# A change to a kernel

A Trainium2 kernel in Tile for eight cores. Each change is traced through the code before it is run; then its result is given, and at the end why.

## The inputs

From the reference program:

~~~python
kernel_name = 'mk_adj_preln_d2_adj_128_77babb'
~~~

The reference program's inputs, by name, type and shape, before any split over the cores:

~~~text
x: bfloat16 [8, 2048, 128]
adj: bfloat16 [2048, 2048]
L0_gnn_Theta1: bfloat16 [640, 128]
L0_gnn_bias: bfloat16 [128]
L1_gnn_w: bfloat16 [128, 128]
L1_gnn_a_src: bfloat16 [128]
L1_gnn_a_dst: bfloat16 [128]
~~~

## The kernel

This version passes the check below.

~~~python
from concourse import mybir, bass, libnrt
A = mybir.AluOpType
AF = mybir.ActivationFunctionType
BF = mybir.dt.bfloat16
F32 = mybir.dt.float32
E = mybir.EngineType
NB = 16
EPS = 1e-5
SAFE = 13.0
def input_shard_spec():
    return {"x": (("core_a", "core_b", "hbm"), None, None)}
def route(arm, dst_rank):
    lg = arm.logical - arm.logical % 8 + dst_rank
    lg %= libnrt.TRN2_NUM_CORES_PER_NODE
    pd = libnrt.logical_to_physical_core_id(lg, arm.node_id_4, trn_type="TRN2")
    ps = arm.pa.phys
    pa = libnrt.PhysicalAddress.from_phys(pd)
    assert pd // 8 == ps // 8
    return pa, libnrt.get_dma_mask_from_physical(ps, pd)
def arrivals(arm, dst_rank):
    n = 0
    base = arm.logical - arm.logical % 8
    pd = libnrt.logical_to_physical_core_id((base + dst_rank) % 128, arm.node_id_4, trn_type="TRN2")
    for r in range(1, 8):
        ps = libnrt.logical_to_physical_core_id((base + r) % 128, arm.node_id_4, trn_type="TRN2")
        n += libnrt.get_dma_mask_from_physical(ps, pd).bit_count()
    return n
def kernel(tc, ins, outs):
    nc = tc.nc
    x, adj = ins["x"], ins["adj"]
    out = outs[0]
    pid = nc.partition_id()
    def rows(ap):
        return ap.rearrange("(c p t) f -> p c t f", c=4, t=4)
    evd = nc.dram_tensor("evd", [4, 8, 128, 512], BF)
    groups = [list(range(8))]
    with tc.sbuf_pool(name="sb", bufs=1) as sb, tc.sbuf_pool(name="wk", bufs=3) as wk, \
            tc.psum_pool(name="pp", bufs=2) as pp:
        xs = sb.tile([128, NB, 128], BF, name="xs")
        adjs = sb.tile([128, NB, 2048], BF, name="adjs")
        a = [adjs[:, k, :] for k in range(NB)]
        a2 = [adjs[:, 2 * k:2 * k + 2, :].rearrange("p a b -> p (a b)") for k in range(NB // 2)]
        th = sb.tile([128, 5, 128], BF, name="th")
        wext = sb.tile([128, 129], BF, name="wext")
        bias = sb.tile([128, 128], BF, name="bias")
        nc.vector.memset(bias[:], 0.0)
        zer = sb.tile([128, 512], BF, name="zer")
        nc.vector.memset(zer[:], 0.0)
        one0 = sb.tile([128, 128], BF, name="one0")
        nc.vector.memset(one0[:], 0.0)
        nc.vector.memset(one0[0:1, :], 1.0)
        asd = sb.tile([128, 2, 128], BF, name="asd")
        for c in range(4):
            nc.sync.dma_start(out=xs[:, 4 * c:4 * c + 4, :], in_=rows(x[0])[:, c])
        av = rows(adj)
        for k in range(NB):
            nc.sync.dma_start(out=a[k], in_=av[:, k // 4, k % 4])
            if k == 6:
                nc.sync.dma_start(out=bias[0:1, :], in_=ins["L0_gnn_bias"].rearrange("(a f) -> a f", a=1))
                nc.sync.dma_start(out=th[:], in_=ins["L0_gnn_Theta1"].rearrange("(m f) o -> f m o", m=5))
        nc.sync.dma_start(out=wext[:, 0:128], in_=ins["L1_gnn_w"][:, :])
        nc.sync.dma_start(out=asd[:, 0, :], in_=ins["L1_gnn_a_src"].rearrange("(a f) -> a f", a=1).to_broadcast([128, 128]))
        nc.sync.dma_start(out=asd[:, 1, :], in_=ins["L1_gnn_a_dst"].rearrange("(a f) -> a f", a=1).to_broadcast([128, 128]))
        idn = sb.tile([128, 128], BF, name="idn")
        nc.gpsimd.memset(idn[:], 0.0)
        nc.gpsimd.affine_select(out=idn[:], in_=idn[:], pattern=[[-1, 128]], compare_op=A.not_equal,
                                fill=1.0, base=0, channel_multiplier=1)
        mone = sb.tile([128, 1], F32, name="mone")
        nc.gpsimd.memset(mone[:], -1.0)
        epst = sb.tile([128, 1], F32, name="epst")
        nc.gpsimd.memset(epst[:], EPS)
        def layernorm(src, dst, nd):
            n = src.shape[1]
            st = wk.tile([128, 4, 6], F32, name="st")
            mv = wk.tile([128, 4, 2], F32, name="mv")
            for t in range(n):
                nc.vector.bn_stats(st[:, t, :], src[:, t, :])
                nc.vector.bn_aggr(mv[:, t, :], st[:, t, :])
            rs = wk.tile([128, 4], F32, name="rs")
            nc.scalar.activation(rs[:, 0:n], mv[:, 0:n, 1], AF.Ln, bias=epst[:])
            nc.scalar.activation(rs[:, 0:n], rs[:, 0:n], AF.Exp, scale=-0.5)
            if nd < n:
                nm = wk.tile([128, 4], F32, name="nm")
                nc.vector.scalar_tensor_tensor(nm[:, nd:n], mv[:, nd:n, 0], -1.0, rs[:, nd:n], A.mult, A.mult)
            if nd:
                tmp = wk.tile([128, 4, 128], BF, name="lnt", bufs=2)
                for t in range(nd):
                    nc.vector.tensor_scalar(tmp[:, t, :], src[:, t, :], mv[:, t, 0:1], rs[:, t:t + 1], A.subtract, A.mult)
                nc.vector.tensor_scalar(dst[:, 0:nd, :], tmp[:, 0:nd, :], 0.0, None, A.max)
            for t in range(nd, n):
                nc.scalar.activation(dst[:, t, :], src[:, t, :], AF.Relu, bias=nm[:, t:t + 1], scale=rs[:, t:t + 1])
        nc.scalar.preload_act_table_set("natural_log_exp_and_others")
        h0 = [sb.tile([128, 4, 128], BF, name=f"h0_{c}") for c in range(4)]
        h0T = [sb.tile([128, 8, 128], BF, name=f"h0T_{c}") for c in range(2)]
        with tc.manual_schedule(engines={mybir.EngineType.Activation}):
            for c in range(4):
                layernorm(xs[:, 4 * c:4 * c + 4, :], h0[c][:], 4 if c == 0 else 2)
        t24 = wk.tile([128, 128], F32, name="t24", bufs=1)
        nc.vector.tensor_tensor(t24[:], th[:, 2, :], th[:, 4, :], A.add)
        thA = sb.tile([128, 128], BF, name="thA")
        nc.vector.tensor_tensor(thA[:], th[:, 0, :], t24[:], A.subtract)
        thB = sb.tile([128, 128], BF, name="thB")
        nc.vector.tensor_tensor(thB[:], th[:, 1, :], th[:, 3, :], A.add)
        thC = sb.tile([128, 128], BF, name="thC")
        nc.vector.tensor_scalar(thC[:], t24[:], 2.0, None, A.mult)
        mB = [sb.tile([128, NB, 512], BF, name=f"mB{jc}") for jc in range(4)]
        wv = [a[k].rearrange("p (c q t) -> p c t q", c=4, t=4) for k in range(NB)]
        p1T = [sb.tile([128, 512], BF, name=f"p1T{c}") for c in range(4)]
        p1v = [p1T[c][:].rearrange("p (q t) -> p t q", t=4) for c in range(4)]
        xb = sb.tile([128, NB, 128], BF, name="xb")
        with tc.psum_pool(name="p1", bufs=1) as p1:
            acc = [p1.tile([128, 512], F32, name=f"acc{q}") for q in range(4)]
            for w in range(10):
                nc.tensor.matmul(acc[w % 4][:], lhsT=zer[:, 0:128], rhs=zer[:], start=True, stop=True)
            for k in range(NB):
                for q in range(4):
                    nc.tensor.matmul(acc[q][:], lhsT=h0[k // 4][:, k % 4, :], rhs=a[k][:, 512 * q:512 * q + 512],
                                     start=(k == 0), stop=(k == NB - 1))
                if k in (9, 10):
                    h = k - 9
                    pt = pp.tile([128, 8, 128], BF, name="pt")
                    for j in range(8):
                        nc.tensor.transpose(pt[:, j, :], h0[2 * h + j // 4][:, j % 4, :], idn[:])
                    nc.scalar.copy(h0T[h][:], pt[:])
                if k in (11, 12, 13, 14):
                    c = k - 11
                    px = pp.tile([128, 4, 128], F32, name="px", tag="pz")
                    for t in range(4):
                        nc.tensor.matmul(px[:, t, :], lhsT=h0T[c // 2][:, 4 * (c % 2) + t, :], rhs=thA[:], start=(t == 0), stop=False,
                                         skip_group_check=True)
                        nc.tensor.matmul(px[:, t, :], lhsT=one0[:], rhs=bias[:], start=False, stop=True, skip_group_check=True)
                    nc.scalar.copy(xb[:, 4 * c:4 * c + 4, :], px[:])
            ms = tc.manual_schedule(engines={E.PE, E.DVE, E.Activation, E.Pool})
            ms.__enter__()
            evac = [nc.vector.tensor_copy, nc.scalar.copy]
            Z = h0
            pz = [None] * 4
            def zB(c):
                pz[c] = pp.tile([128, 4, 128], F32, name="pz") if c < 2 else p1.tile([128, 4, 128], F32, name=f"pz{c}", tag=f"acc{c - 2}")
                for t in range(4):
                    nc.tensor.matmul(pz[c][:, t, :], lhsT=h0T[c // 2][:, 4 * (c % 2) + t, :], rhs=thB[:], start=(t == 0), stop=False,
                                     skip_group_check=True)
            def zC(c):
                for t in range(4):
                    nc.tensor.matmul(pz[c][:, t, :], lhsT=p1v[c][:, t, :], rhs=thC[:], start=False, stop=True,
                                     skip_group_check=True)
                evac[c != 2](Z[c][:], pz[c][:])
            cc_cm = tc.collective(replica_groups=groups, shared_outs=[m[:] for m in mB] + [evd[:, :, :, :]], sems=9)
            cc = cc_cm.__enter__()
            mo = [sb.tile([128, 8, 128], BF, name=f"mo{jc}") for jc in range(4)]
            own = [adjs[:, bass.ds(2 * pid + b, 1), :].rearrange("p a (c q t) -> p c t (a q)", c=4, t=4) for b in range(2)]
            def bcast(jc):
                pt = pp.tile([128, 8, 128], BF, name="pt")
                for j in range(8):
                    nc.tensor.transpose(pt[:, j, :], own[j // 4][:, jc, j % 4, :], idn[:])
                nc.vector.tensor_scalar(mo[jc][:], pt[:], 0.0, None, A.is_gt)
                cc.remote_dma_broadcast_einops(mB[jc][:].rearrange("p (r b) f -> p r (b f)", b=2), mo[jc][:].rearrange("p a b -> p (a b)"),
                                               remote_sem=cc.sems[jc], repeat="R p f -> S p R f")
            zB(0)
            zB(1)
            for q in range(4):
                evac[q % 2](p1T[q][:], acc[q][:])
            bcast(0)
            bcast(1)
            zC(0)
            zC(1)
            zB(2)
            zB(3)
            zC(2)
            zC(3)
        wa = sb.tile([128, 2], F32, name="wa")
        for q in range(2):
            tmp = wk.tile([128, 128], F32, name="wtmp", bufs=1)
            nc.vector.tensor_tensor(tmp[:], wext[:, 0:128], asd[:, q, :], A.mult)
            nc.vector.reduce_sum(wa[:, q:q + 1], tmp[:], axis=mybir.AxisListType.X)
        wsb = sb.tile([128, 128], BF, name="wsb")
        nc.vector.memset(wsb[:], 1.0)
        wsq = sb.tile([128, 4], BF, name="wsq")
        nc.vector.tensor_tensor(wsq[:, 0:2], wa[:], wa[:], A.mult)
        safe = sb.tile([128, 1], F32, name="safe")
        unsafe = sb.tile([128, 1], mybir.dt.int32, name="unsafe")
        flag = []
        def guard():
            pf = pp.tile([128, 2], F32, name="pf", tag="pt")
            nc.tensor.matmul(pf[:], lhsT=wsb[:], rhs=wsq[:, 0:2], start=True, stop=True)
            nc.vector.reduce_sum(safe[:], pf[:], axis=mybir.AxisListType.X)
            nc.vector.tensor_scalar(safe[:], safe[:], SAFE, None, A.is_le)
            nc.vector.tensor_scalar(unsafe[:], safe[:], -1.0, 1.0, A.mult, A.add)
            nc.vector.tensor_scalar(wa[:], wa[:], safe[:], None, A.mult)
            nc.vector.tensor_scalar(wext[:, 0:128], wext[:, 0:128], safe[:], None, A.mult)
            nc.vector.tensor_copy(wext[:, 128:129], wa[:, 1:2])
            nc.vector.tensor_scalar(wsb[:], wsb[:], wa[:, 0:1], None, A.mult)
            flag.append(nc.values_load(unsafe[0:1, 0:1], min_val=0, max_val=1))
        x1all = sb.tile([128, NB, 128], F32, name="x1")
        x1 = [x1all[:, 4 * c:4 * c + 4, :] for c in range(4)]
        hh = [sb.tile([128, 4, 129], BF, name=f"hh{c}") for c in range(4)]
        dq = [sb.tile([128, 4], F32, name=f"dq{c}") for c in range(4)]
        dv = [sb.tile([128, 4], F32, name=f"dv{c}") for c in range(4)]
        r = sb.tile([128, 4, 512], BF, name="r")
        h2T = [p1T[c][:].rearrange("p (a b) -> p a b", a=4) for c in range(4)]
        pzs, lns, sd = {}, {}, {}
        def hop2(g, lo, hi):
            c, h = g // 2, g % 2
            if lo == 0:
                pzs[g] = pp.tile([128, 2, 128], F32, name="pz")
            for m in range(lo, hi):
                t, k = 2 * h + m // 17, m % 17
                o = pzs[g][:, m // 17, :]
                if k < NB:
                    nc.tensor.matmul(o, lhsT=wv[k][:, c, t, :], rhs=Z[k // 4][:, k % 4, :], start=(k == 0), stop=False)
                else:
                    nc.tensor.matmul(o, lhsT=idn[:], rhs=xb[:, 4 * c + t, :], start=False, stop=True)
        def xv(g):
            return x1[g // 2][:, 2 * (g % 2):2 * (g % 2) + 2, :]
        def post1(g):
            nc.vector.scalar_tensor_tensor(xv(g), pzs[g][:], 0.0, xs[:, 2 * g:2 * g + 2, :], A.max, A.add)
            st = wk.tile([128, 4, 6], F32, name="st")
            mv = wk.tile([128, 4, 2], F32, name="mv")
            for t in range(2):
                nc.vector.bn_stats(st[:, t, :], xv(g)[:, t, :])
            for t in range(2):
                nc.vector.bn_aggr(mv[:, t, :], st[:, t, :])
            rs = wk.tile([128, 4], F32, name="rs")
            lns[g] = mv, rs
        def post1b(g):
            mv, rs = lns[g]
            nc.scalar.activation(rs[:, 0:2], mv[:, 0:2, 1], AF.Ln, bias=epst[:])
            nc.scalar.activation(rs[:, 0:2], rs[:, 0:2], AF.Exp, scale=-0.5)
        def post2(g):
            mv, rs = lns[g]
            nm = wk.tile([128, 4], F32, name="nm")
            nc.vector.scalar_tensor_tensor(nm[:, 0:2], mv[:, 0:2, 0], -1.0, rs[:, 0:2], A.mult, A.mult)
            h2 = wk.tile([128, 2, 128], BF, name="h2", bufs=3)
            for t in range(2):
                nc.scalar.activation(h2[:, t, :], xv(g)[:, t, :], AF.Relu, bias=nm[:, t:t + 1], scale=rs[:, t:t + 1])
            lns[g] = h2
        def post3(g):
            c, h = g // 2, g % 2
            pt = pp.tile([128, 2, 128], BF, name="pt")
            for t in range(2):
                nc.tensor.transpose(pt[:, t, :], lns[g][:, t, :], idn[:])
            nc.scalar.copy(h2T[c][:, 2 * h:2 * h + 2, :], pt[:])
        def post4(g):
            c, h = g // 2, g % 2
            b = slice(2 * h, 2 * h + 2)
            ps = pp.tile([128, 258], F32, name="ps", tag="pt")
            for t in range(2):
                nc.tensor.matmul(ps[:, 256 + t:257 + t], lhsT=h2T[c][:, 2 * h + t, :], rhs=wext[:, 128:129], start=True, stop=True)
            nc.tensor.matmul(ps[:, 0:256], lhsT=wsb[:], rhs=h2T[c][:, b, :].rearrange("p a b -> p (a b)"), start=True, stop=True)
            ph = pp.tile([128, 2, 128], F32, name="ph", tag="pt")
            for t in range(2):
                nc.tensor.matmul(ph[:, t, :], lhsT=h2T[c][:, 2 * h + t, :], rhs=wext[:, 0:128], start=True, stop=True)
            nc.scalar.activation(dq[c][:, b], ps[:, 256:258], AF.Exp, scale=0.8)
            nc.scalar.activation(r[:, c, 256 * h:256 * h + 256], ps[:, 0:256], AF.Exp, scale=0.8)
            nc.scalar.activation(dv[c][:, b], ps[:, 256:258], AF.Exp, scale=0.2)
            sd[g] = ph
        def post5(g, act=False):
            c, h = g // 2, g % 2
            for t in range(2):
                o, v = hh[c][:, 2 * h + t, 0:128], dv[c][:, 2 * h + t:2 * h + t + 1]
                if act or t == 1:
                    nc.scalar.activation(o, sd[g][:, t, :], AF.Copy, scale=v)
                else:
                    nc.vector.tensor_scalar(o, sd[g][:, t, :], v, None, A.mult)
            nc.scalar.copy(hh[c][:, 2 * h:2 * h + 2, 128], dv[c][:, 2 * h:2 * h + 2])
        spare = []
        def ts(jc, ics, b0=0, b1=4, h=None):
            ni = len(ics)
            if h is None:
                if spare:
                    tt = spare.pop()
                elif ni == 2:
                    tt = wk.tile([128, 4096], BF, name="tw", bufs=1)[:]
                else:
                    tt = wk.tile([128, 2048], BF, name="tt", bufs=3)[:]
                tt = tt[:, 0:2048 * ni].rearrange("p (i j b) -> p i j b", i=4 * ni, j=4)
                h = {"tt": tt}
                for n, ic in enumerate(ics):
                    h[ic] = mB[jc][:, 4 * ic:4 * ic + 4, :].rearrange("p i (j b) -> p i j b", j=4), tt[:, 4 * n:4 * n + 4]
            rr = r[:, ics[0]:ics[-1] + 1, :].rearrange("p a (i b) -> p (a i) b", b=128)
            for t in range(b0, b1):
                nc.vector.tensor_scalar(h["tt"][:, :, t, :], rr, dq[jc][:, t:t + 1], 1.0, A.mult, A.max)
            return h
        zed = {}
        def zs(jc, ics, b0=0, b1=4, h=None):
            h = ts(jc, ics, 0, 0) if h is None else h
            for t in range(b0, b1):
                nc.scalar.activation(h["tt"][:, :, t, :], r[:, ics[0]:ics[-1] + 1, :].rearrange("p a (i b) -> p (a i) b", b=128),
                                     AF.Relu, scale=dq[jc][:, t:t + 1], bias=mone[:])
            for ic in ics:
                zed[jc, ic] = h[ic][1]
            return h
        def tm(h, ic, eng=None, b=slice(0, 4), z=False, i=slice(0, 4)):
            m, w = h[ic][0][:, i, b], h[ic][1][:, i, b]
            (eng or nc.vector).tensor_tensor(w if z else m, m, w, A.mult)
        def P(jc, jb, ic, ib):
            return mB[jc][:, 4 * ic + ib, 128 * jb:128 * jb + 128]
        pg = {}
        done = {}
        def gat(ic, jcs, p2, half=(0, 1)):
            if ic not in pg:
                pool, tag = [(p2, "pg0"), (p2, "pg1"), (pp, "pz"), (pp, "pt")][ic]
                pg[ic] = [pool.tile([128, 2, 129], F32, name=f"pg{ic}_{h}", tag=tag) for h in range(2)]
                done[ic] = [0, 0]
            for jc in jcs:
                jc, z = jc if isinstance(jc, tuple) else (jc, False)
                for h in half:
                    done[ic][h] += 1
                for jb in range(4):
                    for t in range(4):
                        if t // 2 in half:
                            n = done[ic][t // 2]
                            nc.tensor.matmul(pg[ic][t // 2][:, t % 2, :], lhsT=zed[jc, ic][:, t, jb, :] if z else P(jc, jb, ic, t),
                                             rhs=hh[jc][:, jb, :], start=(n == 1 and jb == 0 and t % 2 == 0),
                                             stop=(n == (4 if ic < 2 else 6) and jb == 3), skip_group_check=True)
        res = {}
        tmps = {}
        def fin1(ic):
            tmps[ic] = wk.tile([128, 4, 128], F32, name="fint", bufs=1)
            rc = wk.tile([128, 4], F32, name="rc")
            for h in range(2):
                nc.vector.reciprocal(rc[:, 2 * h:2 * h + 2], pg[ic][h][:, :, 128])
                for t in range(2):
                    b = 2 * h + t
                    nc.scalar.activation(tmps[ic][:, b, :], pg[ic][h][:, t, 0:128], AF.Copy, scale=rc[:, b:b + 1])
        def slow():
            wide = a2
            d, e = [wide[k].bitcast(F32) for k in range(2)]
            ng, ar = wide[2][:, 0:2048], wide[2][:, 2048:4096]
            hs = wide[3][:, 0:2048].rearrange("p (k f) -> p k f", f=128)
            pe = wide[3][:, 2048:4096]
            pT = wide[4][:, 0:2048].rearrange("p (k f) -> p k f", f=128)
            w0, wr, ones = [wide[4][:, 2048 + 128 * n:2176 + 128 * n] for n in range(3)]
            aa = wide[4][:, 2432:2688].rearrange("p (q f) -> p q f", q=2)
            ws = wide[4][:, 2688:2689]
            v2 = wide[4][:, 2816:4096].bitcast(F32)
            tmp, wv2, sc, mx = v2[:, 0:128], v2[:, 128:130], v2[:, 130:130 + NB], v2[:, 150:152]
            nc.sync.dma_start(out=w0, in_=ins["L1_gnn_w"][:, :])
            for q, n in enumerate(["L1_gnn_a_src", "L1_gnn_a_dst"]):
                nc.sync.dma_start(out=aa[:, q, :], in_=ins[n].rearrange("(a f) -> a f", a=1).to_broadcast([128, 128]))
                nc.vector.tensor_tensor(tmp, w0, aa[:, q, :], A.mult)
                nc.vector.reduce_sum(wv2[:, q:q + 1], tmp, axis=mybir.AxisListType.X)
            nc.vector.tensor_copy(ws, wv2[:, 0:1])
            nc.vector.memset(ones, 1.0)
            nc.vector.tensor_scalar(wr, ones, wv2[:, 1:2], None, A.mult)
            for c in range(4):
                p = pp.tile([128, 4, 128], F32, name="pd", tag="pt")
                nc.tensor.matmul(p[:].rearrange("p a b -> p (a b)"), lhsT=wr, rhs=h2T[c][:, :, :].rearrange("p a b -> p (a b)"), start=True, stop=True)
                nc.vector.tensor_copy(d.rearrange("p (c q t) -> p c t q", c=4, t=4)[:, c], p[:])
                p = pp.tile([128, 4, 128], F32, name="pd", tag="pt")
                for t in range(4):
                    nc.tensor.matmul(p[:, t, :], lhsT=h2T[c][:, t, :], rhs=w0, start=True, stop=True)
                nc.vector.tensor_copy(hs[:, 4 * c:4 * c + 4, :], p[:])
            pv = pe.rearrange("p (c q t) -> p c t q", c=4, t=4)
            p = pp.tile([128, NB], F32, name="pc", tag="pt")
            for k in range(NB):
                nc.tensor.matmul(p[:, k:k + 1], lhsT=h2T[k // 4][:, k % 4, :], rhs=ws, start=(k == 0), stop=True, skip_group_check=True)
            nc.vector.tensor_copy(sc[:, 0:NB], p[:])
            with tc.For_i(0, NB) as k:
                nc.sync.dma_start(out=ar, in_=adj.rearrange("(s t) w -> s t w", t=4)[bass.ds((k // 4) * 128, 128), bass.ds(k % 4, 1), :]
                                  .rearrange("s a w -> s (a w)"))
                nc.vector.tensor_scalar(e, d, sc[:, bass.ds(k, 1)], None, A.add)
                nc.vector.scalar_tensor_tensor(e, e, 0.2, e, A.mult, A.max)
                nc.vector.tensor_scalar(ng, ar, 0.0, -1e38, A.is_le, A.mult)
                nc.vector.tensor_tensor(e, e, ng, A.add)
                nc.vector.reduce_max(mx[:, 0:1], e, axis=mybir.AxisListType.X)
                nc.vector.tensor_scalar(mx[:, 0:1], mx[:, 0:1], -1.0, None, A.mult)
                nc.scalar.activation(pe, e, AF.Exp, bias=mx[:, 0:1])
                nc.vector.reduce_sum(mx[:, 1:2], pe, axis=mybir.AxisListType.X)
                nc.vector.reciprocal(mx[:, 1:2], mx[:, 1:2])
                for b in range(2):
                    p = pp.tile([128, 8, 128], BF, name="pq", tag="pt")
                    for j in range(8):
                        nc.tensor.transpose(p[:, j, :], pv[:, 2 * b + j // 4, j % 4, :], idn[:])
                    nc.vector.tensor_copy(pT[:, 8 * b:8 * b + 8, :], p[:])
                p = pp.tile([128, 128], F32, name="po", tag="pt")
                for j in range(NB):
                    nc.tensor.matmul(p[:], lhsT=pT[:, j, :], rhs=hs[:, j, :], start=(j == 0), stop=(j == NB - 1))
                xk = x1all[:, bass.ds(k, 1), :].rearrange("p a f -> p (a f)")
                nc.vector.scalar_tensor_tensor(xk, p[:], mx[:, 1:2], xk, A.mult, A.add)
        def fin2(ic, eng=None):
            res[ic] = wk.tile([128, 4, 128], BF, name="res", bufs=4)
            (eng or nc.vector).tensor_tensor(res[ic][:], tmps[ic][:], x1[ic][:], A.add)
        def fin(ic, h):
            if ic not in res:
                res[ic] = wk.tile([128, 4, 128], BF, name="res", bufs=4)
            rc = wk.tile([128, 4], F32, name="rc")
            nc.vector.reciprocal(rc[:, 0:2], pg[ic][h][:, :, 128])
            for t in range(2):
                b = 2 * h + t
                nc.vector.scalar_tensor_tensor(res[ic][:, b, :], pg[ic][h][:, t, 0:128], rc[:, t:t + 1],
                                               x1[ic][:, b, :], A.mult, A.add)
        ov = out[:, :, :].rearrange("r (c p t) f -> c r p (t f)", c=4, t=4)
        def send(ic, lo=0, hi=4, sem=None):
            sem = cc.sems[4 + ic if sem is None else sem]
            lo, hi = 128 * lo, 128 * hi
            src = res[ic][:].rearrange("p a b -> p (a b)")[:, lo:hi]
            for arm in tc.SwitchCoreId([E.Pool], n=256):
                if arm.logical % 8:
                    pa, mask_ = route(arm, 0)
                    cc.remote_dma(evd[ic, arm.logical % 8, :, lo:hi], src, remote_sem=sem, pid=pa.pnc, routing_id=pa.rid,
                                  dma_engine_mask=mask_)
                else:
                    cc.wait_inc(sem, arrivals(arm, 0), acquire=[evd[ic, 1:8, :, lo:hi]])
            nc.sync.dma_start(out=ov[ic][0][:, lo:hi], in_=src, cond=pid == 0)
            nc.sync.dma_start(out=ov[ic][1:8, :, lo:hi], in_=evd[ic, 1:8, :, lo:hi], cond=pid == 0)
        with tc.psum_pool(name="p2", bufs=2) as p2:
            PL = nc.gpsimd
            hop2(0, 0, 8)
            bcast(2)
            hop2(0, 8, 17)
            bcast(3)
            hop2(0, 17, 30)
            guard()
            hop2(0, 30, 34)
            H = {}
            def tsq(key, jc, ics, j0, j1):
                for t in range(j0, j1):
                    def f(t=t):
                        H[key] = ts(jc, ics, t, t + 1, H.get(key))
                    yield f
            def arrive(jc):
                return 0, 0, lambda: cc.wait_inc(cc.sems[jc], 16, acquire=[mB[jc][:]])
            queue = [(.26, 1, f) for f in tsq("00", 0, [0], 0, 4)]
            queue += [arrive(0), (0, 1, lambda: tm(H["00"], 0, PL))]
            queue += [(.26, 2, f) for f in tsq("10", 1, [0], 0, 2)]
            queue += [arrive(1), (0, 2, lambda: tm(H["10"], 0, PL, slice(0, 2)))]
            queue += [(.26, 3, f) for f in tsq("10", 1, [0], 2, 4)]
            queue += [(0, 3, lambda: tm(H["10"], 0, PL, slice(2, 4)))]
            queue += [(.26, 3, f) for f in tsq("01", 0, [1], 0, 4)]
            queue += [(0, 3, lambda: tm(H["01"], 1, PL))]
            queue += [(.26, 3, f) for f in tsq("11", 1, [1], 0, 4)]
            queue += [(.57, 3, lambda b=b: tm(H["11"], 1, b=slice(b, b + 2))) for b in (0, 2)]
            queue += [(.4, 4, f) for f in tsq("2", 2, [0, 1], 0, 2)]
            queue += [(.4, 5, f) for f in tsq("2", 2, [0, 1], 2, 4)]
            queue += [arrive(2), (0, 5, lambda: tm(H["2"], 1, PL))]
            queue += [(.57, 5, lambda b=b: tm(H["2"], 0, b=slice(b, b + 2))) for b in (0, 2)]
            def work(budget, half):
                while queue and queue[0][1] <= half and budget >= queue[0][0] - .05:
                    c, _, f = queue.pop(0)
                    f()
                    budget -= c
            for g in range(7):
                post1(g)
                if g > 0:
                    work(.6, g - 2)
                    hop2(g + 1, 0, 10)
                    post3(g - 1)
                    post1b(g)
                    hop2(g + 1, 10, 20)
                    post4(g - 1)
                    post2(g)
                    work(.35, g - 2)
                    post5(g - 1)
                    hop2(g + 1, 20, 34)
                    if g < 6:
                        work(.6, g - 1)
                else:
                    post1b(g)
                    post2(g)
                    hop2(g + 1, 0, 34)
            post1(7)
            spare.extend(a2)
            gat(0, [0], p2)
            post3(6)
            post1b(7)
            post4(6)
            post2(7)
            gat(2, [0], p2)
            post3(7)
            work(9, 5)
            post4(7)
            gat(1, [0], p2)
            cc.wait_inc(cc.sems[3], 16, acquire=[mB[3][:]])
            post5(6, True)
            post5(7, True)
            gat(0, [1], p2)
            gat(2, [2], p2)
            gat(0, [2], p2)
            T3 = ts(3, [0, 1])
            T0 = zs(0, [2, 3])
            tm(T3, 0)
            gat(0, [3], p2)
            tm(T3, 1)
            with tc.If(flag[0], preferred_fallthrough_block=True):
                slow()
            gat(1, [1], p2)
            T1 = ts(1, [2, 3])
            fin1(0)
            tm(T0, 2, PL, slice(0, 2), z=True)
            gat(1, [2, 3], p2)
            fin2(0)
            send(0)
            T2 = zs(2, [2, 3], 0, 2)
            tm(T0, 2, PL, slice(2, 4), z=True)
            tm(T1, 2)
            fin1(1)
            zs(2, [2, 3], 2, 4, T2)
            gat(3, [0, 2], p2)
            T4 = ts(3, [2, 3])
            fin2(1)
            send(1)
            tm(T0, 3, PL, slice(0, 2), z=True)
            tm(T0, 3, PL, slice(2, 4), z=True)
            gat(2, [1, (0, True)], p2)
            tm(T4, 2)
            gat(2, [3], p2)
            tm(T2, 2, z=True)
            gat(2, [(2, True)], p2)
            tm(T1, 3)
            fin1(2)
            gat(3, [1, (0, True)], p2)
            fin2(2, PL)
            send(2)
            tm(T4, 3)
            gat(3, [3], p2)
            tm(T2, 3, i=slice(0, 2), z=True)
            gat(3, [(2, True)], p2, (0,))
            tm(T2, 3, i=slice(2, 4), z=True)
            gat(3, [(2, True)], p2, (1,))
            fin(3, 0)
            send(3, 0, 2)
            fin(3, 1)
            send(3, 2, 4, 8)
        ms.__exit__(None, None, None)
        cc_cm.__exit__(None, None, None)
~~~

## The check

Each version is built for the chip and then run in the instruction-level simulator with its race detector on. The run must end, and the outputs must be finite and agree with the reference within bounds. A version can fail by a data race, a semaphore race, a deadlock, NaN or inf, wrong values, a read of memory that it has not written, or a refusal by the build. The simulator fills memory that was never written with NaN and refuses most reads of bytes that still belong to an earlier tile. Tile gives a tile its slot at its first write; tiles of one tag take their slots in the order in which the code first writes them, while other ready work may be reordered; a deadlock over slots is found when the kernel is built.

## Change 1, to the kernel above

~~~diff
--- before.py
+++ after.py
@@ -83,7 +83,7 @@
                 nm = wk.tile([128, 4], F32, name="nm")
                 nc.vector.scalar_tensor_tensor(nm[:, nd:n], mv[:, nd:n, 0], -1.0, rs[:, nd:n], A.mult, A.mult)
             if nd:
-                tmp = wk.tile([128, 4, 128], BF, name="lnt", bufs=2)
+                tmp = wk.tile([128, 4, 128], BF, name="lnt", bufs=1)
                 for t in range(nd):
                     nc.vector.tensor_scalar(tmp[:, t, :], src[:, t, :], mv[:, t, 0:1], rs[:, t:t + 1], A.subtract, A.mult)
                 nc.vector.tensor_scalar(dst[:, 0:nd, :], tmp[:, 0:nd, :], 0.0, None, A.max)
@@ -145,16 +145,18 @@
                     nc.tensor.matmul(pz[c][:, t, :], lhsT=p1v[c][:, t, :], rhs=thC[:], start=False, stop=True,
                                      skip_group_check=True)
                 evac[c != 2](Z[c][:], pz[c][:])
-            cc_cm = tc.collective(replica_groups=groups, shared_outs=[m[:] for m in mB] + [evd[:, :, :, :]], sems=9)
+            moa = sb.tile([128, 4, 8, 128], BF, name="mo")
+            evs = sb.tile([128, 8, 512], BF, name="evs")
+            mo = [moa[:, jc] for jc in range(4)]
+            cc_cm = tc.collective(replica_groups=groups, shared_outs=[m[:] for m in mB] + [evd[:, :, :, :], evs[:]], sems=9)
             cc = cc_cm.__enter__()
-            mo = [sb.tile([128, 8, 128], BF, name=f"mo{jc}") for jc in range(4)]
             own = [adjs[:, bass.ds(2 * pid + b, 1), :].rearrange("p a (c q t) -> p c t (a q)", c=4, t=4) for b in range(2)]
             def bcast(jc):
                 pt = pp.tile([128, 8, 128], BF, name="pt")
                 for j in range(8):
                     nc.tensor.transpose(pt[:, j, :], own[j // 4][:, jc, j % 4, :], idn[:])
-                nc.vector.tensor_scalar(mo[jc][:], pt[:], 0.0, None, A.is_gt)
-                cc.remote_dma_broadcast_einops(mB[jc][:].rearrange("p (r b) f -> p r (b f)", b=2), mo[jc][:].rearrange("p a b -> p (a b)"),
+                nc.vector.tensor_scalar(mo[jc], pt[:], 0.0, None, A.is_gt)
+                cc.remote_dma_broadcast_einops(mB[jc][:].rearrange("p (r b) f -> p r (b f)", b=2), mo[jc].rearrange("p a b -> p (a b)"),
                                                remote_sem=cc.sems[jc], repeat="R p f -> S p R f")
             zB(0)
             zB(1)
@@ -393,17 +395,19 @@
         ov = out[:, :, :].rearrange("r (c p t) f -> c r p (t f)", c=4, t=4)
         def send(ic, lo=0, hi=4, sem=None):
             sem = cc.sems[4 + ic if sem is None else sem]
+            ev = evs[:].rearrange("p r f -> r p f") if ic == 0 else evd[ic]
             lo, hi = 128 * lo, 128 * hi
             src = res[ic][:].rearrange("p a b -> p (a b)")[:, lo:hi]
             for arm in tc.SwitchCoreId([E.Pool], n=256):
                 if arm.logical % 8:
                     pa, mask_ = route(arm, 0)
-                    cc.remote_dma(evd[ic, arm.logical % 8, :, lo:hi], src, remote_sem=sem, pid=pa.pnc, routing_id=pa.rid,
+                    cc.remote_dma(ev[arm.logical % 8, :, lo:hi], src, remote_sem=sem, pid=pa.pnc, routing_id=pa.rid,
                                   dma_engine_mask=mask_)
                 else:
-                    cc.wait_inc(sem, arrivals(arm, 0), acquire=[evd[ic, 1:8, :, lo:hi]])
+                    cc.wait_inc(sem, arrivals(arm, 0), acquire=[ev[1:8, :, lo:hi] if ic else evs[:]])
             nc.sync.dma_start(out=ov[ic][0][:, lo:hi], in_=src, cond=pid == 0)
-            nc.sync.dma_start(out=ov[ic][1:8, :, lo:hi], in_=evd[ic, 1:8, :, lo:hi], cond=pid == 0)
+            o, e = (ov[ic][1:8, :, lo:hi], ev[1:8, :, lo:hi])
+            nc.sync.dma_start(out=o if ic else o.rearrange("r p f -> p r f"), in_=e if ic else e.rearrange("r p f -> p r f"), cond=pid == 0)
         with tc.psum_pool(name="p2", bufs=2) as p2:
             PL = nc.gpsimd
             hop2(0, 0, 8)
~~~

### Trace

1. The diff, hunk by hunk.
 - `layernorm`: tag `lnt` in pool `wk` goes from two slots to one (1024 bytes per partition each).
 - Collective setup: four `mo{jc}` tiles become one tile `moa` [128, 4, 8, 128], created before `tc.collective`. A new tile `evs` [128, 8, 512] BF (8192 bytes per partition) joins `shared_outs`.
 - `bcast`: `mo[jc]` is now a view `moa[:, jc]`, used without `[:]`.
 - `send`: for `ic == 0` the landing buffer is `evs` in SBUF instead of `evd[0]` in DRAM. The remote write, the acquire and the final output DMA change with it. Semaphore indices stay the same.

2. One slot for `lnt`: can it lock? `layernorm` runs four times, with `nd` = 4, 2, 2, 2. Each time the tile is written by `nc.vector.tensor_scalar(tmp[:, t, :], ...)` and read only by `nc.vector.tensor_scalar(dst[:, 0:nd, :], tmp[:, 0:nd, :], ...)`. Writer and last reader are both VectorE. Call c+1's first write waits for call c's max. That max needs `rs` from call c's Ln and Exp, which precede all of call c+1's activations in the pinned ScalarE order. The Relu activations read `src`, `nm` and `rs`, never `tmp`. No edge goes from an earlier call to a later one, so there is no cycle.

3. Does the added SBUF fit? The sum is needed, and it depends on whether `tw` is ever created. Its line is reached only if `ts` gets two `ics` while `spare` is empty.
 - Queue by hand: `work(.6, 1)` at g=2 runs two "00" items. At g=3, "00" ends, its arrive and tm run, and then "10" items 0 and 1 with arrive(1). At g=4, "10" items 2 and 3 and their tm run.
 - At g=5 the calls run two, one and one "01" items, then its tm and one "11" item. At g=6 they run two and one "11" items, leaving .09, which is below .57 - .05.
 - The first "2" item therefore runs in `work(9, 5)`, after `spare.extend(a2)`. The later two-`ics` calls also pop from the eight entries of `a2`. `tw` is never created.

4. Bytes per partition.
 - Pool `sb`: xs 4096, adjs 65536, th 1280, wext 258, bias 256, zer 1024, one0 256, asd 512, idn 256, mone and epst 8. The subtotal is 73482.
 - h0 4096, h0T 4096, thA/B/C 768, mB 65536, p1T 4096, xb 4096, moa 8192, evs 8192. The subtotal is 172554.
 - wa, wsb, wsq, safe and unsafe 280, x1 8192, hh 4128, dq and dv 128, r 4096. The total is 189378.
 - Pool `wk`: st 288, mv 96, rs 48, nm 48, rc 48, lnt 1024, t24 512, wtmp 512, h2 1536, tt 12288, fint 2048, res 4096. The total is 22544.
 - Together they make 211922. Rounding each slot to 32 bytes adds 30 (wext), 56 (mone, epst), 104 (wa, wsq, safe, unsafe), 128 (dq, dv), 96 (hh) and 144 (rs, nm, rc), giving 212480.
 - The Trainium skill's page on SBUF gives about 208 KiB usable per partition after the descriptor scratch, which is 212992. The margin is a few hundred bytes. With `lnt` at two slots the sum would be 213504, over the limit, so the first hunk is what makes room. Any constant area of the builder is not printed, and the margin is thin.

5. Is `moa` written correctly? `moa[:, jc]` has shape [128, 8, 128], the same as `pt`. `mo[jc].rearrange("p a b -> p (a b)")` gives 1024 contiguous elements, as before. The four regions are disjoint (2048 bytes each), each written once by `is_gt` and then read by its own broadcast. Even a dependency taken over the whole tile would only make write jc+1 wait for a read that finishes unaided. Closed.

6. The remote write: does it land in the right bytes? On core r, `ev[r, :, 0:512]` of the "r p f" view of `evs` leaves [p, f], with partition as dim 0 and 512 elements at offset 512·r. The source `res[0]` flattened is [128, 512]. For r = 1 the bytes are 1024 to 2047 of each partition; for r = 4, 4096 to 5119; for r = 7, 7168 to 8191. The regions are disjoint and inside 8192. A DMA may write SBUF, and dim 0 steps one row, so the partition rule is kept.

7. Could the write arrive while core 0 still uses those bytes? `evs` has its own tag in a one-buffer pool and no other local writer. It stands in `shared_outs` when the collective opens, as the `mB` tiles do, which are also remotely filled without an earlier local write. No earlier tile holds the slot.

8. The count on the semaphore: `send(0)` uses `cc.sems[4]` alone. The others use 5, 6, 7 and, for the second half of chunk 3, 8. Senders use the mask from `route`, and `arrivals(arm, 0)` sums the bit counts of those masks over r = 1..7. Neither depends on the destination's memory space, and the transfer shape is still [128, 512]. The count matches.

9. The read: core 0's `cc.wait_inc(sem, ..., acquire=[evs[:]])` precedes the output DMA in the code and covers all of `evs`. The DMA reads `ev[1:8, :, 0:512]` turned to "p r f", shape [128, 7, 512], with dim 0 the partition. Does it touch row 0, which nobody writes? The slice starts at 1, so no. Rows 1 to 7 are all counted by the wait. On cores 1 to 7 the read is skipped by `cond=pid == 0`.

10. The destination `o` is `ov[0][1:8, :, 0:512]`, reordered by the same "r p f -> p r f". Element (p, r, f) on both sides is replica r's row, so values match. Row 0 still comes from `src`. `o` and `e` are defined on every call.

11. Chunks 1 to 3: `ev = evd[ic]`, and `ev[1:8, :, lo:hi] if ic else evs[:]` picks the old DRAM slice. For `send(3, 0, 2)` it covers columns 0 to 255 and for `send(3, 2, 4, 8)` columns 256 to 511, as before. `evd[0]` is now neither written nor read.

12. Weighing: no race, count error or unwritten read was found. The riskiest new access is core 0's read of `evs`, closed by the `wait_inc` on `cc.sems[4]` with `acquire=[evs[:]]`. What remains is a build refusal, either over the thin margin or over the intermediate view of `evs` with the partition axis second; every operand finally passed has the partition first. The forecast is that it passes.

Verdict before the run: it passes the check (chance of passing: 77 in 100).

### Result

The version passed the check.

## Why change 1 passed

A near version failed with a data race:

~~~text
concourse.bass_interp.WorkerRaceCondition: Worker process crashed during simulation: 1 (exit code 1)
Worker 1 raised bass_rust.RaceCondition: Multi-core race on mo_408: prior op issued by core 0, current op issued by core 4 (detected on core 0)
[cut]
~~~

From that version to this one:

~~~diff
--- before.py
+++ after.py
@@ -84,5 +84,5 @@
                 nc.vector.scalar_tensor_tensor(nm[:, nd:n], mv[:, nd:n, 0], -1.0, rs[:, nd:n], A.mult, A.mult)
             if nd:
-                tmp = wk.tile([128, 4, 128], BF, name="lnt", bufs=2)
+                tmp = wk.tile([128, 4, 128], BF, name="lnt", bufs=1)
                 for t in range(nd):
                     nc.vector.tensor_scalar(tmp[:, t, :], src[:, t, :], mv[:, t, 0:1], rs[:, t:t + 1], A.subtract, A.mult)
@@ -147,6 +147,7 @@
                 evac[c != 2](Z[c][:], pz[c][:])
             moa = sb.tile([128, 4, 8, 128], BF, name="mo")
+            evs = sb.tile([128, 8, 512], BF, name="evs")
             mo = [moa[:, jc] for jc in range(4)]
-            cc_cm = tc.collective(replica_groups=groups, shared_outs=[m[:] for m in mB] + [evd[:, :, :, :], moa[:]], sems=9)
+            cc_cm = tc.collective(replica_groups=groups, shared_outs=[m[:] for m in mB] + [evd[:, :, :, :], evs[:]], sems=9)
             cc = cc_cm.__enter__()
             own = [adjs[:, bass.ds(2 * pid + b, 1), :].rearrange("p a (c q t) -> p c t (a q)", c=4, t=4) for b in range(2)]
@@ -395,5 +396,5 @@
         def send(ic, lo=0, hi=4, sem=None):
             sem = cc.sems[4 + ic if sem is None else sem]
-            ev = moa[:].rearrange("p a b f -> p (a b f)").rearrange("p (r f) -> r p f", r=8) if ic == 0 else evd[ic]
+            ev = evs[:].rearrange("p r f -> r p f") if ic == 0 else evd[ic]
             lo, hi = 128 * lo, 128 * hi
             src = res[ic][:].rearrange("p a b -> p (a b)")[:, lo:hi]
@@ -404,5 +405,5 @@
                                   dma_engine_mask=mask_)
                 else:
-                    cc.wait_inc(sem, arrivals(arm, 0), acquire=[ev[1:8, :, lo:hi] if ic else moa[:]])
+                    cc.wait_inc(sem, arrivals(arm, 0), acquire=[ev[1:8, :, lo:hi] if ic else evs[:]])
             nc.sync.dma_start(out=ov[ic][0][:, lo:hi], in_=src, cond=pid == 0)
             o, e = (ov[ic][1:8, :, lo:hi], ev[1:8, :, lo:hi])
~~~

The riskiest place is where chunk 0's rows land on core 0. A peer's `cc.remote_dma(ev[arm.logical % 8, :, lo:hi], src, ...)` follows the peer's own `res[0]`, and through the acquired `mB` tiles the arrival of core 0's mask rows at that peer. No printed line makes it wait until core 0's broadcasts have also finished reading their source for the other receivers.

The near version landed those rows in `moa`. Core 0 also writes `moa` with `is_gt` and reads it as the source of its four mask broadcasts. Its run stopped with a multi-core race on `mo_408`, the tile named "mo", between an operation issued by core 0 and one issued by core 4. The message does not name the pair, but core 4 touches core 0's `moa` only with its `send(0)` row, so the other operation is one of core 0's own uses of `moa`. Which one is not printed; a broadcast's read is the likely one, since nothing orders it for the other receivers.

Here `evs = sb.tile([128, 8, 512], BF, name="evs")` has no local writer, and its only printed local reader is the output DMA after `wait_inc`. That call executes nothing itself, but later reads of `acquire=[evs[:]]` wait for the count. The seven rows are disjoint, and row 0 is neither sent nor read. The rule comes from the code and the message: the bytes that a remote write fills need an order against every local use of those bytes. `lnt` at one slot helps make room and closes no cycle.

On a chip. No chip run of this version is shown, and a pass in the simulator leaves that open.

The trace in hindsight. The forecast was right. Steps 7 and 9 decided it: `evs` has no other local writer, and its reader follows the acquire. Step 4's sums 73482, 172554, 189378, 22544, 211922 and 212480 recount. The result settles the doubts of steps 4 and 12: the thin margin and the partition-second intermediate view were accepted by the build. Step 7 leaned partly on `mB` being treated alike.

To carry over. When a remote write's landing buffer moves into SBUF, list every local read and write of those bytes on the receiver and find what orders the sender behind each; bytes with no local use before the acquired read need no such order behind a local use.
